# Post-LN layer kernel: tensor-engine order of short products, hand-over of normalise and low-key work between Vector and Pool, and extra clock-keeping matmuls at start-up

A Trainium2 kernel in raw Bass, reviewed for correctness before it was run.

## The reference

~~~python
import numpy as np
import jax
import jax.numpy as jnp
def _softmax(x, axis=-1):
    return jax.nn.softmax(x, axis=axis)
def _gelu(x):
    return jax.nn.gelu(x, approximate=True)
def _silu(x):
    return jax.nn.silu(x)
def _sigmoid(x):
    return jax.nn.sigmoid(x)
def _layernorm(x, axis=-1, eps=1e-05):
    m = jnp.mean(x, axis=axis, keepdims=True)
    v = jnp.var(x, axis=axis, keepdims=True)
    return (x - m) / jnp.sqrt(v + eps)
def _scatter_add(tgt, idx, src, axis=0):
    return tgt.at[idx].add(src)
def _segment_sum(src, seg, n):
    return jax.ops.segment_sum(src, seg, n)
kernel_name = 'mk_seq_postln_d1_jaxref_r8_ff2d49'
def setup_inputs(seed: int=0):
    np.random.seed(seed)
    _w = jnp.asarray
    def _L0_attn_setup():
        import jax, jax.numpy as jnp
        import numpy as np
        B, S, D = (2, 256, 256)
        H, G = (16, 4)
        HD = D // H
        KV = HD * G
        key = jax.random.key(seed)
        ks = jax.random.split(key, 5)
        scale = 1.0 / np.sqrt(D)
        return {'x': jax.random.normal(ks[0], (B, S, D), dtype=jnp.float32), 'Wqkv': jax.random.normal(ks[1], (D, D + 2 * KV), dtype=jnp.float32) * scale, 'bqkv': jax.random.normal(ks[2], (D + 2 * KV,), dtype=jnp.float32) * 0.01, 'Wout': jax.random.normal(ks[3], (D, D), dtype=jnp.float32) * scale, 'bout': jax.random.normal(ks[4], (D,), dtype=jnp.float32) * 0.01}
    _L0_attn_in = _L0_attn_setup()
    def _L0_ffn_setup():
        import jax, jax.numpy as jnp
        import numpy as np
        GROUP_SIZE = 64
        def ternary_quant(w_fp32, g=GROUP_SIZE):
            w = w_fp32.astype(jnp.bfloat16)
            w_g = w.reshape(-1, g)
            scale = jnp.clip(jnp.mean(jnp.abs(w_g), axis=-1, keepdims=True), 1e-08, None)
            q = jnp.clip(jnp.round(w_g / scale), -1, 1)
            w_hat = (q * scale).reshape(w.shape)
            return w + jax.lax.stop_gradient(w_hat - w)
        def rms_norm(x):
            eps = jnp.finfo(x.dtype).eps.astype(jnp.float32)
            xf = x.astype(jnp.float32)
            inv = jax.lax.rsqrt(jnp.mean(xf * xf, axis=-1, keepdims=True) + eps)
            return (xf * inv).astype(x.dtype)
        key = jax.random.key(seed)
        k1, k2, k3 = jax.random.split(key, 3)
        B, S, D = (2, 256, 256)
        H = 4 * D
        x = jax.random.normal(k1, (B, S, D), dtype=jnp.float32).astype(jnp.bfloat16)
        w_gate_up = jax.random.normal(k2, (2 * H, D), dtype=jnp.float32) * 0.02
        w_proj = jax.random.normal(k3, (D, H), dtype=jnp.float32) * 0.02
        return {'x': x, 'w_gate_up': w_gate_up, 'w_proj': w_proj}
    _L0_ffn_in = _L0_ffn_setup()
    _d = {'L0_attn_x': _L0_attn_in['x'], 'L0_attn_Wqkv': _L0_attn_in['Wqkv'], 'L0_attn_bqkv': _L0_attn_in['bqkv'], 'L0_attn_Wout': _L0_attn_in['Wout'], 'L0_attn_bout': _L0_attn_in['bout'], 'L0_ffn_w_gate_up': _L0_ffn_in['w_gate_up'], 'L0_ffn_w_proj': _L0_ffn_in['w_proj']}
    _x0 = _d['L0_attn_x']
    _d['L0_attn_x'] = jax.random.normal(jax.random.fold_in(jax.random.key(seed), 1), (16, 256, 256), dtype=_x0.dtype)
    del _x0
    return _d
def reference(L0_attn_x, L0_attn_Wqkv, L0_attn_bqkv, L0_attn_Wout, L0_attn_bout, L0_ffn_w_gate_up, L0_ffn_w_proj):
    def _L0_attn_ref(x, Wqkv, bqkv, Wout, bout):
        import jax, jax.numpy as jnp
        import numpy as np
        B, S, D = (2, 256, 256)
        H, G = (16, 4)
        HD = D // H
        KV = HD * G
        b, s, _ = x.shape
        qkv = x @ Wqkv + bqkv
        q, k, v = jnp.split(qkv, [D, D + KV], axis=-1)
        q = q.reshape(b, s, H, HD)
        k = jnp.tile(k.reshape(b, s, G, HD), (1, 1, H // G, 1))
        v = jnp.tile(v.reshape(b, s, G, HD), (1, 1, H // G, 1))
        scores = jnp.einsum('bqhd,bkhd->bhqk', q, k) / HD
        prob = jax.nn.softmax(scores, axis=-1)
        out = jnp.einsum('bhqk,bkhd->bqhd', prob, v).reshape(b, s, D)
        return out @ Wout + bout
    def _L0_ffn_ref(x, w_gate_up, w_proj):
        import jax, jax.numpy as jnp
        import numpy as np
        GROUP_SIZE = 64
        def ternary_quant(w_fp32, g=GROUP_SIZE):
            w = w_fp32.astype(jnp.bfloat16)
            w_g = w.reshape(-1, g)
            scale = jnp.clip(jnp.mean(jnp.abs(w_g), axis=-1, keepdims=True), 1e-08, None)
            q = jnp.clip(jnp.round(w_g / scale), -1, 1)
            w_hat = (q * scale).reshape(w.shape)
            return w + jax.lax.stop_gradient(w_hat - w)
        def rms_norm(x):
            eps = jnp.finfo(x.dtype).eps.astype(jnp.float32)
            xf = x.astype(jnp.float32)
            inv = jax.lax.rsqrt(jnp.mean(xf * xf, axis=-1, keepdims=True) + eps)
            return (xf * inv).astype(x.dtype)
        wq_gu = ternary_quant(w_gate_up)
        gu = jnp.einsum('bsd,hd->bsh', x, wq_gu)
        gate, up = jnp.split(gu, 2, axis=-1)
        h = jax.nn.silu(gate) * up
        hn = rms_norm(h)
        wq_p = ternary_quant(w_proj)
        return jnp.einsum('bsh,dh->bsd', hn, wq_p)
    x = L0_attn_x
    x = _layernorm(x + _L0_attn_ref(x, L0_attn_Wqkv, L0_attn_bqkv, L0_attn_Wout, L0_attn_bout), axis=-1)
    x = _layernorm(x + _L0_ffn_ref(x, L0_ffn_w_gate_up, L0_ffn_w_proj), axis=-1)
    return x
_drawn_inputs = setup_inputs
def setup_inputs(seed=0):
    import zlib
    import numpy as np
    out = dict(_drawn_inputs(seed))
    spreads = {}
    factors = {'L0_attn_bqkv': 5.485, 'L0_attn_bout': 5.462}
    for name, (base, spread) in spreads.items():
        noise = np.random.default_rng([zlib.crc32(name.encode()), seed]).standard_normal(out[name].shape)
        drawn = base * np.exp(spread * noise) if base else spread * noise
        out[name] = jnp.asarray(drawn.astype(out[name].dtype))
    for name, factor in factors.items():
        out[name] = (out[name] * factor).astype(out[name].dtype)
    return out
~~~

## The kernel before

This version passed the check below.

Parts that the change does not touch are left out, as marked.

~~~python
from contextlib import ExitStack
import concourse.bass as bass
from concourse import mybir
ALU = mybir.AluOpType
ACT = mybir.ActivationFunctionType
AX = mybir.AxisListType
F32 = mybir.dt.float32
F32R = mybir.dt.float32r
BF16 = mybir.dt.bfloat16
P = 128
B, S, D = 16, 256, 256
H, G, HD = 16, 4, 16
KV = G * HD
F = 4 * D
TT = S // P
DT = D // P
FT = F // P
Q_GROUP = 64
BLOCK = 32
LN_EPS = 1e-5
RMS_EPS = 2.0 ** -23
SLOTS = 8
LOAD_X = 0
X_T = 1
PROJ_Q = 2
PROJ_K = 4
SAVE_Q = 2
STACK_QK = 3
STACK_REST = 8
MAX0 = 9
PROJ_V = 7
SHIFT_T = (13, 17)
EXP0 = 15
PV0 = 16
PV_NORM = (20, 24)
PV_BACK = (21, 25)
LOAD_RES = 22
ADD_BOUT = 24
PROJ_O = 26
# ... lines 40 to 43 left out
Y_COPY = 40
TWO_BANKS = SLOTS * (B - 1) + EXP0 + SLOTS
SUM_SQ = 40
LN2_STATS = 42
LN2_APPLY = 48
STORE = 50
X_HIGH = 1
Q_COPY = 2
Q_LOW = 2
V_COPY = 7
SHIFT_SPLIT = (13, 17)
O_ADD = 26
RSTD1 = 27
X1_HIGH = 29
X1_LOW = 30
GATE0 = 31
H0 = 31
H_HIGH0 = 32
H_LOW0 = 32
MEAN_SQ = 40
INV = 40
RSTD2 = 44
SHORT_ORDER = ("max0", "q", "max1", "sq", "k", "shift0", "o", "shift1", "v", "x", "x1")
SHORT_OFFSET = {"v": PROJ_V, "x": X_T, "q": PROJ_Q, "shift0": SHIFT_T[0], "shift1": SHIFT_T[1],
                "o": PROJ_O, "k": PROJ_K, "x1": X1_T, "sq": SUM_SQ}
SHORT_USES = [(m, name) for m in range(SLOTS) for name in SHORT_ORDER
              if name not in SHORT_OFFSET or SHORT_OFFSET[name] % SLOTS == m]
BANK_TABLE = {0: {"max0": 2, "max1": 1, "sq": 0},
              1: {"max0": 0, "max1": 2, "x": 0, "shift1": 1},
              2: {"max0": 2, "max1": 0, "q": 1, "o": 2},
              3: {"max0": 2, "max1": 1},
              4: {"max0": 0, "max1": 2, "k": 1},
              5: {"max0": 2, "max1": 1, "shift0": 0, "x1": 2},
              6: {"max0": 0, "max1": 1},
              7: {"max0": 0, "max1": 1, "v": 0}}
BANK = {(m, name): BANK_TABLE[m][name] for m, name in SHORT_USES}
W_READ = (1, 2, 3, 5, 8, 10, 12, 14, 16, 18, 20, 22)
W_MAKE = 1
W_TURN = (5, 8, 9, 10, 12, 14, 16, 18, 20, 22, 24, 26)
W_LATER = 9
CLOCK_FROM, CLOCK_TO = 2, 30
W_POOL_FROM = 4
LAST = SLOTS * B + STORE
LATE = SLOTS * (B + 1)
LOOP_FROM, BODY = 64, 2 * SLOTS
LOOPS = (SLOTS * B - LOOP_FROM) // BODY
def first_head(c):
    return 8 * (c // 4) + c % 4
def quadrant(g, i):
    return 2 * (g % 2) + i
class Step:
    def __init__(self, b, s, it):
        self.b, self.s, self.it = b, s, it
        self.par = b % 2
    def count(self, per, extra):
        v = per * self.b + extra
        assert self.it is None or v > 0
        return v if self.it is None else self.it * (2 * per) + v
    def count2(self, per, extra):
        v = per * (self.b // 2) + extra
        assert self.it is None or v > 0
        return v if self.it is None else self.it * per + v
    def seq(self):
        return self.b if self.it is None else self.it * 2 + self.b
class Slot:
    def __init__(self, t, it=None):
        self.t, self.it = t, it
    def once(self, offset):
        if (self.t - offset) % SLOTS:
            return None
        return self.chunk(offset)
    def chunk(self, offset):
        b, s = divmod(self.t - offset, SLOTS)
        if self.it is None and not 0 <= b < B:
            return None
        return Step(b, s, self.it)
def wait(eng, sem, value):
    if isinstance(value, int):
        if value > 0:
            eng.wait_ge(sem, value)
    else:
        eng.wait_ge(sem, value)
def run_slots(eng, slot):
    for t in range(LOOP_FROM):
        slot(Slot(t))
    with eng.Fori(0, LOOPS) as it:
        for t in range(BODY):
            slot(Slot(LOOP_FROM + t, it))
    for t in range(LOOP_FROM + BODY * LOOPS, LAST):
        slot(Slot(t))
def keys(n):
    if n.it is None and n.t == PROJ_Q:
        return Step(0, 0, None)
    st = n.once(PROJ_K)
    return st if st and (st.it is not None or st.b) else None
def late(n):
    return n.it is None and n.t >= LATE
def sums_on_dve(st):
    return st.it is None and st.b == B - 1
def previous_use(slot, position, uses):
    for back in range(slot.t + 1):
        earlier = Slot(slot.t - back, slot.it)
        for use in sorted(uses, key=lambda u: -u[1]):
            st = earlier.once(use[0])
            if st and (back or use[1] < position):
                return st, use
    return None
def postln_layer(nc, x, Wqkv, bqkv, Wout, bout, w_gate_up, w_proj, out):
    ctx = ExitStack()
    with ctx:
        def sb(name, shape, dt=F32):
            return ctx.enter_context(nc.sbuf_tensor(name, shape, dt))
        def ps(name, shape, dt=F32):
            return ctx.enter_context(nc.psum_tensor(name, shape, dt))
        def sem(name):
            return ctx.enter_context(nc.semaphore(name))
        NGU = 2 * F // P
        wgu_raw = sb("wgu_raw", [P, NGU, D])
        wp_raw = sb("wp_raw", [P, DT, F])
        PW = 2 * D
        PG = PW // Q_GROUP
# ... lines 165 to 170 left out
        w_half = sb("w_half", [P, PG], BF16)
        wguT = sb("wguT", [P, DT, 2 * F], F32R)
        wpT = sb("wpT", [P, FT, D], F32R)
        wqkv = sb("wqkv", [P, DT, D + 2 * KV])
# ... lines 175 to 191 left out
        q_dram = nc.dram_tensor("q_dram", [2, 2, D, S], F32)
        k_dram = nc.dram_tensor("k_dram", [2, 2, KV, S], F32)
        SROWS = 4 * HD
        PAD = SROWS + 1
        XROWS = PAD + 2
# ... lines 197 to 202 left out
        NB = S // BLOCK
# ... lines 204 to 283 left out
        for r in range(0, NGU, 2):
            pieces.append((wgu_raw[:, r:r + 2, :],
                           w_gate_up.rearrange("(t p) d -> p t d", p=P)[:, r:r + 2, :], [a * D + k * P for k in range(DT) for a in range(2)],
                           wguT[:, :, r * P:(r + 2) * P]))
        for k in range(0, FT, 2):
            pieces.append((wp_raw[:, :, k * P:(k + 2) * P],
                           w_proj.rearrange("(t p) d -> p t d", p=P)[:, :, k * P:(k + 2) * P], [r * 2 * P + a * P for a in range(2) for r in range(DT)],
                           wpT[:, k:k + 2, :]))
        turn_banks = (ffn_ps, down_ps)
        def alternate(n, st):
            return n.it is None and n.t >= TWO_BANKS and st.s % 2 == 1
        def gate_up_bank(n, st, half):
            return exp_ps[:, half, 0:S] if alternate(n, st) else ffn_ps[:, half, :]
        def piece(n, later):
            return W_READ.index(n.t - later) if n.it is None and n.t - later in W_READ else None
        def turned_piece(n, later):
            return W_TURN.index(n.t - later) if n.it is None and n.t - later in W_TURN else None
        def w_dve_count(c):
            return 3 * min(c, W_POOL_FROM) + max(c - W_POOL_FROM, 0)
        def w_pool_count(c):
            return 2 * min(c, W_POOL_FROM) + 4 * max(c - W_POOL_FROM, 0)
        block = ctx.enter_context(nc.Block())
        @block.sync
        def _(sp):
            sp.dma_start(xn[:, 0], x[0].rearrange("(t p) d -> p t d", p=P)).then_inc(x_loaded[0], 16)
            sp.dma_start(xn[:, 1], x[1].rearrange("(t p) d -> p t d", p=P)).then_inc(x_loaded[1], 16)
            for c in range(W_LATER):
                sp.dma_start(pieces[c][0], pieces[c][1]).then_inc(w_loaded[c], 16)
            def sp_wait(semaphore, value):
                wait(sp, semaphore, value)
                if not isinstance(value, int):
                    sp.sem_inc(sp_waited, 1)
            def stack_queries(st, half):
                for c in range(4):
                    sp.dma_start(
                        q_st[c * HD:(c + 1) * HD, st.par, half * H // 2:(half + 1) * H // 2].bitcast(F32),
                        q_dram[st.par, c // 2, half * D // 2:(half + 1) * D // 2].rearrange("(h d) t -> d h t", d=HD)
                    ).then_inc(q_stacked[half][st.par], 16)
            def stack_keys(st):
                sp_wait(k_saved[st.par], st.count2(16, 16))
                for c in range(4):
                    sp.dma_start(
                        k_st[c * HD:(c + 1) * HD, st.par].bitcast(F32),
                        k_dram[st.par, c % 2].rearrange("(g d) t -> d g t", d=HD)).then_inc(k_stacked[st.par], 16)
            def slot(n):
                if st := keys(n):
                    sp_wait(k_lo, st.count(1, 1))
                    sp_wait(k_stacked[st.par], st.count2(64, 0))
                    sp.dma_start(k_dram[st.par].rearrange("a p t -> p a t"), k_p[:].bitcast(F32)
                                 ).then_inc(k_saved[st.par], 16)
                if st := n.once(LOAD_RES):
# ... lines 335 to 345 left out
                if n.it is None and n.t == STACK_QK + 1:
                    for g in range(G):
                        for i in range(2):
                            at, row = BLOCK * quadrant(g, i) + HD * (g // 2), HD * (g + 4 * i)
                            sp.dma_start(wo[at:at + HD], Wout.rearrange("(h r) n -> r h n", h=2)[row:row + HD]
                                         ).then_inc(wo_loaded, 16)
                    sp.dma_start(bo[:], bout.partition_broadcast(P)).then_inc(wo_loaded, 16)
                    for c in range(W_LATER, len(pieces)):
                        sp.dma_start(pieces[c][0], pieces[c][1]).then_inc(w_loaded[c], 16)
# ... lines 355 to 383 left out
        def _(pe):
            def products(dst, lhs, rhs, start=True, stop=True):
                pairs = list(zip(lhs, rhs))
                for i, (a, b) in enumerate(pairs):
# ... lines 388 to 390 left out
            def turn_weights(c):
# ... lines 392 to 395 left out
                for i, at in enumerate(pieces[c][2]):
                    last = pe.transpose(turn_banks[c % 2][:].rearrange("p a b -> p (a b)").bitcast(BF16)[:, i * P:(i + 1) * P],
                                        flat[:, at:at + P], ident_bf[:])
                last.then_inc(w_tr, 1)
            released_by = {"v": (v_copied, 1, 1), "x": (xT_copied, 1, 1), "q": (q_read, 1, 1), "shift0": (shift_split, 2, 1),
                           "shift1": (shift_split, 2, 2),
# ... lines 402 to 404 left out
            for (m, name), bank in BANK.items():
# ... lines 406 to 410 left out
                short_users[bank].append(use)
            def use_short(n, name):
                if found := previous_use(n, SHORT_ORDER.index(name), short_users[BANK[n.t % SLOTS, name]]):
                    st, (_, _, released, per, extra) = found
                    wait(pe, released, st.count(per, extra))
                return short(n, name)
            def max_scores(n, st, i):
                if i == 0 and st.s == 0:
                    wait(pe, k_stacked[st.par], st.count2(64, 64))
# ... lines 420 to 423 left out
                for t in range(TT):
                    last = pe.matmul(bank[:, t * S:(t + 1) * S], q_st[0:PAD, st.par, head, t * P:(t + 1) * P],
                                     k_st[0:PAD, st.par, st.s % 4, :], start=True, stop=True)
                last.then_inc(max_scored, 1)
            def exp_scores(st):
                wait(pe, shift_loaded[st.s // 4], st.count(32, 32))
                wait(pe, exp_done, st.count(8, st.s))
                for t in range(TT):
                    last = pe.matmul(exp_ps[:, t, :], k_st[:, st.par, st.s % 4, t * P:(t + 1) * P],
                                     q_st[:, st.par, first_head(st.s):first_head(st.s) + 5:4, :], start=True, stop=True)
                last.then_inc(exp_scored, 1)
            def gate_up(n, st):
                wait(pe, x1T_hi, st.count(1, 1))
# ... lines 437 to 441 left out
                for a in range(2):
                    if a:
                        wait(pe, x1T_lo, st.count(1, 1))
                    for half in range(2):
                        c = half * F + st.s * P
                        first = a == 0 and (half == 0 or alternate(n, st))
                        for k in range(DT):
                            last = pe.matmul(gate_up_bank(n, st, half), wguT[:, k, c:c + P], x1T[a][:, st.par, k, :],
                                             start=first and k == 0, stop=a == 1 and k == DT - 1,
                                             skip_group_check=True)
                last.then_inc(ffn_made, 1)
            def down(st):
                wait(pe, h_lo, st.count(8, st.s + 1))
# ... lines 455 to 457 left out
                for t in range(TT):
                    for a in range(2):
                        last = pe.matmul(down_ps[:, t, :], h_p[a][:, st.s % 4, t * P:(t + 1) * P], wpT[:, st.s, :],
                                         start=(st.s == 0 and t == 0 and a == 0), stop=(st.s == FT - 1 and a == 1),
                                         skip_group_check=True)
                last.then_inc(down_done, 1)
            def times_v(st):
                wait(pe, exp_done, st.count(8, st.s + 1))
# ... lines 466 to 468 left out
                for t in range(TT):
                    for s in (st.s - 1, st.s):
                        for i in range(2):
                            r = 32 * quadrant(s % 4, i)
                            last = pe.matmul(pv_ps[r:r + 32, s % 4 // 2, :], v_ones[:, st.par, t, s % 4, :],
                                             probs[:, s % 4, t, i, :], start=(t == 0), stop=(t == TT - 1),
                                             tile_position=(0, r))
                last.then_inc(pv_done, 1)
            def turn(bank, src, done):
                for i, blk in enumerate(src):
                    last = pe.transpose(bank[:, i * P:(i + 1) * P], blk, ident[:])
                last.then_inc(done, 1)
            def turn_maxima(bank, st, half):
                wait(pe, max_taken, st.count(16, 8 * half + 8))
                pe.transpose(bank[0:H * TT // 2, 0:P], row_max[:, st.par, half * H:(half + 1) * H], ident[:]
                             ).then_inc(shift_turned, 1)
            def keep_clock(n, count):
                if n.it is not None or not CLOCK_FROM <= n.t < CLOCK_TO:
                    return
                turned = sum(at < n.t for at in W_TURN)
# ... lines 489 to 491 left out
                    pe.matmul(turn_banks[turned % 2][:, 0, 0:P], ident[:], ident[:], start=True, stop=True)
            def slot(n):
                if st := n.chunk(FFN0):
                    gate_up(n, st)
                if st := n.chunk(MAX0):
                    if st.it is None and st.b == 0 and st.s == 0:
                        pe.wait_ge(k_ones, 1)
                        pe.wait_ge(q_zeros[0], 1)
                        pe.wait_ge(q_zeros[1], 1)
                    max_scores(n, st, 0)
                if st := n.chunk(EXP0):
                    exp_scores(st)
                if st := n.once(PROJ_Q):
                    bank = use_short(n, "q")
                    wait(pe, xT_copied, st.count(1, 1))
                    if st.it is None and st.b == 0:
                        pe.wait_ge(wqkv_loaded, 16)
                    for m in range(DT):
                        last = products(bank[:, m * S:(m + 1) * S], [wqkv[:, k, m * P:(m + 1) * P] for k in range(DT)],
                                        [xT[:, k, :] for k in range(DT)])
                    last.then_inc(q_made, 1)
                if st := n.chunk(MAX0):
                    max_scores(n, st, 1)
                if (st := n.chunk(PV0)) and st.s % 2:
                    times_v(st)
                if st := n.once(SUM_SQ):
                    bank = use_short(n, "sq")
                    wait(pe, h_summed, st.count(FT - 1, FT - 1))
                    for t in range(TT):
                        last = pe.matmul(bank[:, t:t + 1], sq_sum[:, st.par, t * P:(t + 1) * P], ones[:],
                                         start=True, stop=True)
                    last.then_inc(sq_summed, 1)
                if st := keys(n):
                    bank = use_short(n, "k") if n.t > PROJ_Q else short(n, "k")
                    last = products(bank[:, 0:S], [wqkv[:, k, D:] for k in range(DT)],
                                    [xT[:, k, :] for k in range(DT)])
                    last.then_inc(k_made, 1)
                if st := n.once(SHIFT_T[0]):
                    bank = use_short(n, "shift0")
                    turn_maxima(bank, st, 0)
                if st := n.once(PROJ_O):
                    bank = use_short(n, "o")
                    wait(pe, att_turned, st.count(2, 2))
                    if st.it is None and st.b == 0:
                        pe.wait_ge(wo_loaded, 16 * (2 * G + 1))
                    for t in range(TT):
                        last = products(bank[:, t * D:(t + 1) * D], [attT[:, m, t * P:(t + 1) * P] for m in range(DT)],
                                        [wo[:, m, :] for m in range(DT)])
                    last.then_inc(o_made, 1)
                if st := n.once(SHIFT_T[1]):
                    bank = use_short(n, "shift1")
                    turn_maxima(bank, st, 1)
                keep_clock(n, 2)
                if st := n.once(PROJ_V):
                    bank = use_short(n, "v")
                    wait(pe, k_copied, st.count(1, 1))
                    turn(bank, [kv_f[:, t * P:(t + 1) * P] for t in range(TT)], v_made)
                keep_clock(n, 2)
                if st := n.chunk(DOWN0):
                    down(st)
                if st := n.once(X_T):
                    bank = use_short(n, "x")
                    wait(pe, x_loaded[st.par], st.count2(16, 16))
                    turn(bank, [xn[:, st.par, t, k * P:(k + 1) * P] for k in range(DT) for t in range(TT)], xT_made)
                if (c := turned_piece(n, 0)) is not None:
                    turn_weights(c)
                if st := n.once(X1_T):
                    bank = use_short(n, "x1")
                    wait(pe, x1_done, st.count(TT, TT))
                    turn(bank, [x1[:, st.par, t, k * P:(k + 1) * P] for k in range(DT) for t in range(TT)], x1_turned)
            run_slots(pe, slot)
        @block.scalar
        def _(act):
            act.dma_start(wqkv[:], Wqkv.rearrange("(t p) n -> p t n", p=P)).then_inc(wqkv_loaded, 16)
            with nc.allow_non_contiguous_dma("bias columns"):
                act.dma_start(bq[:], bqkv[0:D].rearrange("(t p) -> p t", p=P)).then_inc(bias_loaded, 16)
                act.dma_start(bkv[:], bqkv[D:].rearrange("(p o) -> p o", o=1)).then_inc(bias_loaded, 16)
            def read_weights(c):
                raw = pieces[c][0]
# ... lines 571 to 582 left out
            def slot(n):
                if st := n.chunk(FFN0):
                    wait(act, ffn_made, st.count(8, st.s + 1))
                    wait(act, gated_done, st.count(8, st.s - 1))
# ... lines 587 to 606 left out
                if st := n.once(Q_COPY):
                    if st.it is None and st.b == 0:
                        act.wait_ge(bias_loaded, 16 * 2)
                        act.activation(bq_s[:], bq[:], ACT.Identity, scale=1.0 / HD).then_inc(bq_scaled, 1)
                        act.wait_ge(bq_scaled, 1)
                    wait(act, q_made, st.count(1, 1))
                    wait(act, q_lo, st.count(1, 0))
                    for m in range(DT):
                        last = act.activation(q_f[:, m, :], short(n, "q")[:, m * S:(m + 1) * S], ACT.Identity,
                                              bias=bq_s[:, m:m + 1], scale=1.0 / HD)
                    last.then_inc(q_read, 1)
                    if st.it is not None or st.b > 0:
                        wait(act, q_saved[1 - st.par], Step(st.b - 1, 0, st.it).count2(16, 16))
                    wait(act, q_read, st.count(1, 1))
                    high(q_p[:, 0], q_f[:]).then_inc(q_copied, 1)
                if st := keys(n):
                    wait(act, k_made, st.count(1, 1))
                    wait(act, k_lo, st.count(1, 0))
                    wait(act, v_made, st.count(1, 0))
                    if st.it is not None or st.b > 0:
                        wait(act, k_saved[1 - st.par], Step(st.b - 1, 0, st.it).count2(16, 16))
                    act.activation(kv_f[:], short(n, "k")[:, 0:S], ACT.Identity, bias=bkv[:, 0:1])
                    act.activation(k_p[:, 0, :], short(n, "k")[0:KV, 0:S], ACT.Identity, bias=bkv[0:KV, 0:1]
                                   ).then_inc(k_copied, 1)
                if st := n.chunk(H_HIGH0):
                    wait(act, h_done, st.count(8, st.s + 1))
# ... lines 633 to 643 left out
                if st := n.once(X1_HIGH):
                    wait(act, x1_turned, st.count(1, 1))
                    wait(act, ffn_made, st.count(8, -8))
                    high(x1T[0][:, st.par], both(n, "x1")).then_inc(x1T_hi, 1)
                if st := n.once(Y_COPY):
                    wait(act, down_done, st.count(8, 8))
# ... lines 650 to 659 left out
        def _(dve):
            dve.memset(k_st[SROWS:XROWS].bitcast(F32), 1.0).then_inc(k_ones, 1)
            dve.memset(q_st[SROWS:PAD, 0].bitcast(F32), 0.0).then_inc(q_zeros[0], 1)
            def low(dst, src, hi):
                return dve.tensor_tensor(dst, src, hi.bitcast(F32), ALU.subtract)
            def both(n, name):
# ... lines 666 to 673 left out
            def shift_rows(n, st, half):
                src = short(n, f"shift{half}")[0:H * TT // 2, 0:P]
                hi, lo = shift_p[half]
                wait(dve, shift_turned, st.count(2, half + 1))
                wait(dve, shift_loaded[half], st.count(32, 0))
                dve.tensor_scalar(hi[:], src, -1.0, None, ALU.mult).then_inc(shift_hi, 1)
                wait(dve, shift_hi, st.count(2, half + 1))
                dve.scalar_tensor_tensor(lo[:], src, -1.0, hi[:].bitcast(F32), ALU.mult, ALU.subtract
                                         ).then_inc(shift_split, 1)
            def x1_low(n, st):
                wait(dve, x1T_hi, st.count(1, 1))
                low(x1T[1][:, st.par], both(n, "x1"), x1T[0][:, st.par]).then_inc(x1T_lo, 1)
            def tern_weights(c):
                dve.wait_ge(w_act, 3 * c + 3)
                dve.tensor_reduce(w_sum[:], w_abs[:, c % 2], AX.X, ALU.add).then_inc(w_red, 1)
                dve.wait_ge(w_red, 3 * c + 1)
                dve.tensor_scalar(w_scale[:, c % 2], w_sum[:], 1.0 / Q_GROUP, 1e-8, ALU.mult, ALU.max).then_inc(w_red, 1)
                dve.wait_ge(w_red, 3 * c + 2)
                dve.tensor_scalar(w_half[:], w_scale[:, c % 2], 0.5, None, ALU.mult).then_inc(w_red, 1)
                dve.wait_ge(w_red, 3 * c + 3)
                if c >= 4:
                    dve.wait_ge(w_tr, c - 3)
                half = w_half[:].unsqueeze(2).broadcast_to([P, PG, Q_GROUP])
                scale = w_scale[:, c % 2].unsqueeze(2).broadcast_to([P, PG, Q_GROUP])
                hat = w_hat[:, c % 4]
                dve.tensor_tensor(hat, w_abs[:, c % 2], half, ALU.is_gt).then_inc(w_dve, 1)
                if c < W_POOL_FROM:
                    dve.wait_ge(w_dve, 3 * c + 1)
                    dve.tensor_tensor(hat, hat, scale, ALU.mult).then_inc(w_dve, 1)
                    dve.wait_ge(w_dve, 3 * c + 2)
                    dve.tensor_tensor(hat, hat, w_sign[:, c % 2], ALU.mult).then_inc(w_dve, 1)
            def slot(n):
                if st := n.chunk(MAX0):
                    take_maximum(n, st, 0)
                if st := n.once(LN2_STATS):
# ... lines 709 to 711 left out
                    for t in range(TT):
                        dve.scalar_tensor_tensor(r2[:, t, :], y_sb[:, t, :], inv[:, t:t + 1], x1[:, st.par, t, :],
                                                 ALU.mult, ALU.add).then_inc(r2_done, 1)
                    for t in range(TT):
                        wait(dve, r2_done, st.count(TT, t + 1))
# ... lines 717 to 723 left out
                if st := n.chunk(GATE0):
                    wait(dve, tanh_done, st.count(8, st.s + 1))
                    dve.scalar_tensor_tensor(gated[:, st.s % 2, :], tanh[:, st.s % 2, :], 1.0, gate_up_bank(n, st, 1),
                                             ALU.add, ALU.mult).then_inc(gated_done, 1)
                if st := n.chunk(H0):
                    wait(dve, gated_done, st.count(8, st.s + 1))
# ... lines 730 to 733 left out
                if st := n.once(SHIFT_SPLIT[0]):
                    shift_rows(n, st, 0)
                if (st := n.chunk(H_LOW0)) and st.s and sums_on_dve(st):
                    wait(dve, h_squared, st.count(8, st.s + 1))
                    wait(dve, h_summed, st.count(FT - 1, st.s - 1))
                    dve.tensor_tensor(sq_sum[:, st.par, :], sq_sum[:, st.par, :], h_sq[:, st.s % 2, :], ALU.add
                                      ).then_inc(h_summed, 1)
                if (st := n.once(X1_LOW)) and not late(n):
                    x1_low(n, st)
                if st := n.chunk(MAX0):
                    take_maximum(n, st, 1)
                if (c := piece(n, W_MAKE)) is not None:
                    tern_weights(c)
                if st := n.once(SHIFT_SPLIT[1]):
                    shift_rows(n, st, 1)
                if st := n.once(MEAN_SQ):
                    wait(dve, sq_summed, st.count(1, 1))
                    dve.tensor_scalar(ms[:], short(n, "sq")[:, 0:TT], 1.0 / F, 4.0 * RMS_EPS, ALU.mult, ALU.add
                                      ).then_inc(ms_done, 1)
                for half in range(2):
                    if st := n.once(PV_NORM[half]):
                        wait(dve, pv_done, st.count(4, 2 * half + 2))
                        wait(dve, att_done, st.count(2, half))
                        dve.transpose(pvT[:], pv_ps[:].rearrange("p g t -> p (g t)")).then_inc(pv_turned, 1)
                        wait(dve, pv_turned, st.count(2, half + 1))
                        dve.reciprocal(den_r[:], pvT[:].rearrange("p (n e) -> p n e", e=BLOCK)[:, :, HD]
                                       ).then_inc(den_done, 1)
                    if st := n.once(PV_BACK[half]):
                        wait(dve, att_done, st.count(2, half + 1))
                        wait(dve, o_made, st.count(1, 0))
                        dve.transpose(attT[:, half, :], attB[:]).then_inc(att_turned, 1)
                if st := n.once(V_COPY):
                    wait(dve, v_made, st.count(1, 1))
                    wait(dve, pv_done, st.count(4, -4))
                    v = short(n, "v")[:, 0:TT * P].rearrange("p (t r g d) -> p t r g d", t=TT, r=2, g=G)
                    for t in range(TT):
                        last = dve.tensor_copy(v_ones[:, st.par, t, :, 0:HD], v[:, t, 1])
                    last.then_inc(v_copied, 1)
                if st := n.once(O_ADD):
                    wait(dve, o_made, st.count(1, 1))
                    wait(dve, bout_added, st.count(1, 1))
                    wait(dve, x1_done, st.count(TT, 0))
                    dve.tensor_tensor(r1[:], both(n, "o"), res[:, st.par], ALU.add).then_inc(r1_done, 1)
# ... lines 777 to 785 left out
        def _(pool):
# ... lines 787 to 792 left out
            pool.wait_ge(consts_made, 1)
            pool.affine_select(out=ident[:], in_=ident[:], compare_op=ALU.not_equal, fill=1.0, base=0,
                               pattern=[[-1, P]], channel_multiplier=1).then_inc(consts_made, 1)
            pool.wait_ge(consts_made, 2)
            pool.tensor_copy(ident_bf[:], ident[:]).then_inc(consts_made, 1)
            pool.wait_ge(consts_made, 3)
            pool.memset(q_st[SROWS:PAD, 1].bitcast(F32), 0.0).then_inc(q_zeros[1], 1)
            pool.wait_ge(q_zeros[1], 1)
            def rsqrt(dst, src, done):
                pool.tensor_tensor(dst, src, minus_half[:], ALU.pow).then_inc(done, 1)
            def slot(n):
                for half in range(2):
                    if st := n.once(PV_BACK[half]):
                        wait(pool, den_done, st.count(2, half + 1))
                        wait(pool, att_turned, st.count(2, half))
                        pool.tensor_tensor(
                            attB[:].rearrange("p (b g d) -> p g b d", b=NB, g=2),
                            pvT[:].rearrange("p (g b e) -> p g b e", g=2, b=NB)[:, :, :, 0:HD],
                            den_r[:].rearrange("p (g b) -> p g b", g=2).unsqueeze(3).broadcast_to([P, 2, NB, HD]),
                            ALU.mult).then_inc(att_done, 1)
                if st := n.chunk(H_LOW0):
                    wait(pool, h_hi, st.count(8, st.s + 1))
                    wait(pool, down_done, st.count(8, st.s - 3))
                    pool.tensor_tensor(h_p[1][:, st.s % 4, :], h_f[:, st.s % 2, :],
                                       h_p[0][:, st.s % 4, :].bitcast(F32), ALU.subtract).then_inc(h_lo, 1)
                    if st.s and not sums_on_dve(st):
                        wait(pool, h_squared, st.count(8, st.s + 1))
                        wait(pool, h_summed, st.count(FT - 1, st.s - 1))
                        pool.tensor_tensor(sq_sum[:, st.par, :], sq_sum[:, st.par, :], h_sq[:, st.s % 2, :], ALU.add
                                           ).then_inc(h_summed, 1)
                if st := n.once(RSTD1):
                    wait(pool, var1_done, st.count(TT, TT))
                    pool.tensor_tensor(ve1[:], mv1[:, :, 1], ln_eps[:], ALU.add).then_inc(ve1_done, 1)
                    wait(pool, ve1_done, st.count(1, 1))
                    rsqrt(rstd1[:], ve1[:], rstd1_done)
                    wait(pool, rstd1_done, st.count(1, 1))
                    pool.tensor_tensor(mean1[:], mv1[:, :, 0], minus_one[:], ALU.mult).then_inc(mean1_done, 1)
                    wait(pool, mean1_done, st.count(1, 1))
                    pool.tensor_tensor(shift1[:], mean1[:], rstd1[:], ALU.mult).then_inc(shift1_done, 1)
                if st := n.once(INV):
                    wait(pool, ms_done, st.count(1, 1))
                    rsqrt(inv[:], ms[:], inv_done)
                if st := n.once(Q_LOW):
                    wait(pool, q_copied, st.count(1, 1))
                    pool.tensor_tensor(q_p[:, 1], q_f[:], q_p[:, 0].bitcast(F32), ALU.subtract).then_inc(q_lo, 1)
                if st := keys(n):
                    wait(pool, k_copied, st.count(1, 1))
                    pool.tensor_tensor(k_p[:, 1, :], kv_f[0:KV, :], k_p[:, 0, :].bitcast(F32), ALU.subtract
                                       ).then_inc(k_lo, 1)
                if (c := piece(n, W_MAKE)) is not None:
                    pool.wait_ge(w_dve, w_dve_count(c + 1))
                    hat = w_hat[:, c % 4]
                    if c >= W_POOL_FROM:
                        scale = w_scale[:, c % 2].unsqueeze(2).broadcast_to([P, PG, Q_GROUP])
                        pool.tensor_tensor(hat, hat, scale, ALU.mult).then_inc(w_pool, 1)
                        pool.wait_ge(w_pool, w_pool_count(c) + 1)
                        pool.tensor_tensor(hat, hat, w_sign[:, c % 2], ALU.mult).then_inc(w_pool, 1)
                        pool.wait_ge(w_pool, w_pool_count(c) + 2)
                    pool.tensor_tensor(hat, hat, w_bf[:, c % 2], ALU.subtract).then_inc(w_pool, 1)
                    pool.wait_ge(w_pool, w_pool_count(c + 1) - 1)
                    pool.tensor_tensor(hat, hat, w_bf[:, c % 2], ALU.add).then_inc(w_pool, 1)
                if st := n.once(RSTD2):
# ... lines 855 to 858 left out
                    wait(pool, rstd2_done, st.count(1, 1))
                    pool.tensor_tensor(mean2[:], mv2[:, :, 0], minus_one[:], ALU.mult).then_inc(mean2_done, 1)
                    wait(pool, mean2_done, st.count(1, 1))
                    pool.tensor_tensor(shift2[:], mean2[:], rstd2[:], ALU.mult).then_inc(shift2_done, 1)
                if st := n.once(ADD_BOUT):
                    if st.it is None and st.b == 0:
                        pool.wait_ge(wo_loaded, 16 * (2 * G + 1))
                    wait(pool, res_loaded[st.par], st.count2(16, 16))
                    for t in range(TT):
                        last = pool.tensor_tensor(res[:, st.par, t, :], res[:, st.par, t, :], bo[:], ALU.add)
                    last.then_inc(bout_added, 1)
            run_slots(pool, slot)
_INS = ["L0_attn_x", "L0_attn_Wqkv", "L0_attn_bqkv", "L0_attn_Wout", "L0_attn_bout", "L0_ffn_w_gate_up",
        "L0_ffn_w_proj"]
def kernel(**inputs):
# ... lines 874 to 879 left out
    for name in _INS:
        a = _np.ascontiguousarray(inputs[name])
        arrays[f"in_{name}_dram"] = a
        args.append(nc.dram_tensor(f"in_{name}_dram", a.shape, _mybir.dt.from_np(a.dtype), kind="ExternalInput").ap())
    out = nc.dram_tensor("out_0_dram", (B, S, D), _mybir.dt.float32, kind="ExternalOutput").ap()
# ... lines 885 to 888 left out
~~~

## The change

The change shortens the start and end of the pipeline. On TensorE the second half of the score maxima goes ahead of the query projection, the output projection moves up behind it, and `SHORT_ORDER` is rewritten to match. For the first two batches and the last one, the attention normalise runs on VectorE directly after the reciprocal; for the first three batches the low half of the keys is also made there, which takes Pool off the critical path. At slot 8 a run of 18 dummy matmuls keeps the PE clock up while TensorE waits for the first stacked queries and keys.

~~~diff
--- before.py
+++ after.py
@@ -62,9 +62,9 @@
 H_LOW0 = 32
 MEAN_SQ = 40
 INV = 40
 RSTD2 = 44
-SHORT_ORDER = ("max0", "q", "max1", "sq", "k", "shift0", "o", "shift1", "v", "x", "x1")
+SHORT_ORDER = ("max0", "max1", "q", "o", "sq", "k", "shift0", "shift1", "v", "x", "x1")
 SHORT_OFFSET = {"v": PROJ_V, "x": X_T, "q": PROJ_Q, "shift0": SHIFT_T[0], "shift1": SHIFT_T[1],
                 "o": PROJ_O, "k": PROJ_K, "x1": X1_T, "sq": SUM_SQ}
 SHORT_USES = [(m, name) for m in range(SLOTS) for name in SHORT_ORDER
               if name not in SHORT_OFFSET or SHORT_OFFSET[name] % SLOTS == m]
@@ -81,8 +81,9 @@
 W_MAKE = 1
 W_TURN = (5, 8, 9, 10, 12, 14, 16, 18, 20, 22, 24, 26)
 W_LATER = 9
 CLOCK_FROM, CLOCK_TO = 2, 30
+CLOCK_WAIT, CLOCK_LONG = 8, 18
 W_POOL_FROM = 4
 LAST = SLOTS * B + STORE
 LATE = SLOTS * (B + 1)
 LOOP_FROM, BODY = 64, 2 * SLOTS
@@ -139,8 +140,12 @@
 def late(n):
     return n.it is None and n.t >= LATE
 def sums_on_dve(st):
     return st.it is None and st.b == B - 1
+def product_on_pool(st):
+    return st.it is not None or 2 <= st.b < B - 1
+def low_keys_on_pool(st):
+    return st.it is not None or st.b >= 3
 def previous_use(slot, position, uses):
     for back in range(slot.t + 1):
         earlier = Slot(slot.t - back, slot.it)
         for use in sorted(uses, key=lambda u: -u[1]):
@@ -301,8 +306,14 @@
         def w_dve_count(c):
             return 3 * min(c, W_POOL_FROM) + max(c - W_POOL_FROM, 0)
         def w_pool_count(c):
             return 2 * min(c, W_POOL_FROM) + 4 * max(c - W_POOL_FROM, 0)
+        def normalised(eng):
+            return eng.tensor_tensor(
+                attB[:].rearrange("p (b g d) -> p g b d", b=NB, g=2),
+                pvT[:].rearrange("p (g b e) -> p g b e", g=2, b=NB)[:, :, :, 0:HD],
+                den_r[:].rearrange("p (g b) -> p g b", g=2).unsqueeze(3).broadcast_to([P, 2, NB, HD]),
+                ALU.mult).then_inc(att_done, 1)
         block = ctx.enter_context(nc.Block())
         @block.sync
         def _(sp):
             sp.dma_start(xn[:, 0], x[0].rearrange("(t p) d -> p t d", p=P)).then_inc(x_loaded[0], 16)
@@ -500,8 +511,10 @@
                         pe.wait_ge(q_zeros[1], 1)
                     max_scores(n, st, 0)
                 if st := n.chunk(EXP0):
                     exp_scores(st)
+                if st := n.chunk(MAX0):
+                    max_scores(n, st, 1)
                 if st := n.once(PROJ_Q):
                     bank = use_short(n, "q")
                     wait(pe, xT_copied, st.count(1, 1))
                     if st.it is None and st.b == 0:
@@ -509,10 +522,17 @@
                     for m in range(DT):
                         last = products(bank[:, m * S:(m + 1) * S], [wqkv[:, k, m * P:(m + 1) * P] for k in range(DT)],
                                         [xT[:, k, :] for k in range(DT)])
                     last.then_inc(q_made, 1)
-                if st := n.chunk(MAX0):
-                    max_scores(n, st, 1)
+                if st := n.once(PROJ_O):
+                    bank = use_short(n, "o")
+                    wait(pe, att_turned, st.count(2, 2))
+                    if st.it is None and st.b == 0:
+                        pe.wait_ge(wo_loaded, 16 * (2 * G + 1))
+                    for t in range(TT):
+                        last = products(bank[:, t * D:(t + 1) * D], [attT[:, m, t * P:(t + 1) * P] for m in range(DT)],
+                                        [wo[:, m, :] for m in range(DT)])
+                    last.then_inc(o_made, 1)
                 if (st := n.chunk(PV0)) and st.s % 2:
                     times_v(st)
                 if st := n.once(SUM_SQ):
                     bank = use_short(n, "sq")
@@ -528,17 +548,8 @@
                     last.then_inc(k_made, 1)
                 if st := n.once(SHIFT_T[0]):
                     bank = use_short(n, "shift0")
                     turn_maxima(bank, st, 0)
-                if st := n.once(PROJ_O):
-                    bank = use_short(n, "o")
-                    wait(pe, att_turned, st.count(2, 2))
-                    if st.it is None and st.b == 0:
-                        pe.wait_ge(wo_loaded, 16 * (2 * G + 1))
-                    for t in range(TT):
-                        last = products(bank[:, t * D:(t + 1) * D], [attT[:, m, t * P:(t + 1) * P] for m in range(DT)],
-                                        [wo[:, m, :] for m in range(DT)])
-                    last.then_inc(o_made, 1)
                 if st := n.once(SHIFT_T[1]):
                     bank = use_short(n, "shift1")
                     turn_maxima(bank, st, 1)
                 keep_clock(n, 2)
@@ -554,8 +565,10 @@
                     wait(pe, x_loaded[st.par], st.count2(16, 16))
                     turn(bank, [xn[:, st.par, t, k * P:(k + 1) * P] for k in range(DT) for t in range(TT)], xT_made)
                 if (c := turned_piece(n, 0)) is not None:
                     turn_weights(c)
+                if n.it is None and n.t == CLOCK_WAIT:
+                    keep_clock(n, CLOCK_LONG)
                 if st := n.once(X1_T):
                     bank = use_short(n, "x1")
                     wait(pe, x1_done, st.count(TT, TT))
                     turn(bank, [x1[:, st.par, t, k * P:(k + 1) * P] for k in range(DT) for t in range(TT)], x1_turned)
@@ -682,8 +695,12 @@
                                          ).then_inc(shift_split, 1)
             def x1_low(n, st):
                 wait(dve, x1T_hi, st.count(1, 1))
                 low(x1T[1][:, st.par], both(n, "x1"), x1T[0][:, st.par]).then_inc(x1T_lo, 1)
+            def turn_attention(st, half):
+                wait(dve, att_done, st.count(2, half + 1))
+                wait(dve, o_made, st.count(1, 0))
+                dve.transpose(attT[:, half, :], attB[:]).then_inc(att_turned, 1)
             def tern_weights(c):
                 dve.wait_ge(w_act, 3 * c + 3)
                 dve.tensor_reduce(w_sum[:], w_abs[:, c % 2], AX.X, ALU.add).then_inc(w_red, 1)
                 dve.wait_ge(w_red, 3 * c + 1)
@@ -757,12 +774,18 @@
                         dve.transpose(pvT[:], pv_ps[:].rearrange("p g t -> p (g t)")).then_inc(pv_turned, 1)
                         wait(dve, pv_turned, st.count(2, half + 1))
                         dve.reciprocal(den_r[:], pvT[:].rearrange("p (n e) -> p n e", e=BLOCK)[:, :, HD]
                                        ).then_inc(den_done, 1)
-                    if st := n.once(PV_BACK[half]):
-                        wait(dve, att_done, st.count(2, half + 1))
-                        wait(dve, o_made, st.count(1, 0))
-                        dve.transpose(attT[:, half, :], attB[:]).then_inc(att_turned, 1)
+                        if not product_on_pool(st):
+                            wait(dve, den_done, st.count(2, half + 1))
+                            wait(dve, att_turned, st.count(2, half))
+                            normalised(dve)
+                            turn_attention(st, half)
+                    if (st := n.once(PV_BACK[half])) and product_on_pool(st):
+                        turn_attention(st, half)
+                if (st := keys(n)) and not low_keys_on_pool(st):
+                    wait(dve, k_copied, st.count(1, 1))
+                    low(k_p[:, 1, :], kv_f[0:KV, :], k_p[:, 0, :]).then_inc(k_lo, 1)
                 if st := n.once(V_COPY):
                     wait(dve, v_made, st.count(1, 1))
                     wait(dve, pv_done, st.count(4, -4))
                     v = short(n, "v")[:, 0:TT * P].rearrange("p (t r g d) -> p t r g d", t=TT, r=2, g=G)
@@ -801,16 +824,12 @@
             def rsqrt(dst, src, done):
                 pool.tensor_tensor(dst, src, minus_half[:], ALU.pow).then_inc(done, 1)
             def slot(n):
                 for half in range(2):
-                    if st := n.once(PV_BACK[half]):
+                    if (st := n.once(PV_BACK[half])) and product_on_pool(st):
                         wait(pool, den_done, st.count(2, half + 1))
                         wait(pool, att_turned, st.count(2, half))
-                        pool.tensor_tensor(
-                            attB[:].rearrange("p (b g d) -> p g b d", b=NB, g=2),
-                            pvT[:].rearrange("p (g b e) -> p g b e", g=2, b=NB)[:, :, :, 0:HD],
-                            den_r[:].rearrange("p (g b) -> p g b", g=2).unsqueeze(3).broadcast_to([P, 2, NB, HD]),
-                            ALU.mult).then_inc(att_done, 1)
+                        normalised(pool)
                 if st := n.chunk(H_LOW0):
                     wait(pool, h_hi, st.count(8, st.s + 1))
                     wait(pool, down_done, st.count(8, st.s - 3))
                     pool.tensor_tensor(h_p[1][:, st.s % 4, :], h_f[:, st.s % 2, :],
@@ -834,9 +853,9 @@
                     rsqrt(inv[:], ms[:], inv_done)
                 if st := n.once(Q_LOW):
                     wait(pool, q_copied, st.count(1, 1))
                     pool.tensor_tensor(q_p[:, 1], q_f[:], q_p[:, 0].bitcast(F32), ALU.subtract).then_inc(q_lo, 1)
-                if st := keys(n):
+                if (st := keys(n)) and low_keys_on_pool(st):
                     wait(pool, k_copied, st.count(1, 1))
                     pool.tensor_tensor(k_p[:, 1, :], kv_f[0:KV, :], k_p[:, 0, :].bitcast(F32), ALU.subtract
                                        ).then_inc(k_lo, 1)
                 if (c := piece(n, W_MAKE)) is not None:
~~~

## The check

The check is the build for the chip, then a run in the instruction-level simulator with its race detector on. The run must end, and the outputs must be finite and agree with the reference within bounds. The ways it can end:

A. it passes
B. a data race: two accesses to the same memory (SBUF, PSUM or DRAM) that nothing orders, a PSUM bank conflict among them
C. a semaphore race: a wait that different increments can meet, or an increment or clear that is not ordered with a wait and can change what the wait sees
D. deadlock or hang: instructions wait on each other for ever, whether the build finds the cycle, the simulator stops, or the run times out
E. NaN or inf turns up in an output or on the way
F. wrong values: finite, but they differ from the reference by more than the check allows
G. a read of memory that was never written or still holds another tile's data, or an access out of bounds
H. the build refuses the kernel: no space, an operand or instruction that the hardware rules do not allow, or a check of the builder such as low-precision accumulation
I. the chip stops the program with an error

## The review, before the run

**Short banks after the reorder.** The PE slot now runs max0, exp, max1, q, o, pv, sq, k, shift0, shift1, v, x, x1, which agrees with the new `SHORT_ORDER`. The row that matters is m=2, `{"max0": 2, "max1": 0, "q": 1, "o": 2}`.
- max1 takes bank 0 after x of m=1 and waits for `xT_copied`, which q in the same slot needed already.
- q takes bank 1 after shift1 of m=1, through `shift_split`.
- o takes bank 2 after max0 of the same slot, through `max_taken`; VectorE takes max0 first in its slot.
- At m=3, max0 follows o and max1 follows q.

No wait points to a later slot, so this part is safe.

**Normalise on VectorE.** b=0, 1 and 15 use VectorE; all loop trips and b=2..14 use Pool.
- Each half still gives one `att_done` and one `att_turned`.
- `attB` is guarded by `att_turned` at 2b+half, and `attT` by `o_made` at b.
- At the handover to Pool (b=2, slot 37), Pool waits for `att_turned` ≥ 4, which follows VectorE's fourth `att_done`.
- At the handover back (b=15), VectorE has already waited for `att_done` 30.

The increments of the two engines are therefore ordered. The operands are those of the Pool instruction, and all start at partition 0.

**Low keys on VectorE.** b=0, 1, 2 fall at slots 2, 12 and 20.
- VectorE waits for `k_copied`, and ACT has waited for `k_saved` and `k_lo` before rewriting `k_p` and `kv_f`.
- Pool's first `k_lo` (b=3) follows `k_copied` 4, which follows `k_lo` 3.
- VectorE at slot 20 needs only PE and ACT work up to that slot, so no cycle appears.

**Clock matmuls at slot 8.** This place deserves the least trust. The new call stands after the weight transposes:

`if (c := turned_piece(n, 0)) is not None: turn_weights(c)`
`if n.it is None and n.t == CLOCK_WAIT: keep_clock(n, CLOCK_LONG)`

`W_TURN` is (5, 8, 9, ...), so slot 8 is itself a turn slot. `turned_piece` gives c=1, and `turn_weights(1)` writes `turn_banks[1 % 2]`, which is `down_ps`. It then raises `w_tr` to 2.

`keep_clock` computes `turned = sum(at < n.t for at in W_TURN)`. At n.t=8 the strict comparison counts only slot 5, so turned=1. Its matmuls go to `turn_banks[turned % 2][:, 0, 0:P]`, again `down_ps`.

The two older calls stand before `turn_weights` in the slot. There, `turned % 2` names the bank about to be filled, which holds nothing live once piece turned-2 is copied. After `turn_weights(1)` the same formula names the bank just filled.

The byte ranges overlap. Piece 1 puts four 128-column bf16 blocks at bytes 0..1023 per partition. The dummy output is 128 fp32 columns, bytes 0..511, so blocks 0 and 1 are overwritten with an identity.

The copy into `wguT` can start only after `w_tr` reaches 2. The 18 matmuls follow that increment in PE's own stream. Ordering them after the copy would need PE to wait for piece 1's copy. Three lines of `keep_clock` are not shown, but a wait based on `turned` can cover piece 0 at most.

The copy and the matmuls are thus unordered accesses to the same PSUM bytes. The Trainium skill's PSUM page also makes any TensorE write beside another engine's read in one bank and quadrant a collision. If no detector ran, the copy could pick up identity bits as gate/up weights and the values would be wrong; the race report comes first.

**Other.** No new buffer, dtype or DMA is introduced, and the numerics of the moved operations are unchanged. Nothing reads unwritten memory.

Chances: A 6%, B 86%, C 2%, D 1%, E 0.5%, F 3%, G 0.5%, H 0.5%, I 0.5%.

Forecast: B.

## The result

The version failed with a data race.

~~~text
PsumBankConflict: PSUM bank conflict (core 0): Activation READ(down_ps) and the earlier PE WRITE(down_ps) both use PSUM bank 3, partitions 0-31, and nothing orders them: the earlier instruction is PE instruction #66 and engine Activation is only synchronized with PE instructions through #48. Two engines may not access one 2048-byte PSUM bank within the same 32-partition quadrant at the same time, reads included and whether or not their bytes overlap (here partitions 0-127 on PE and 0-127 on Activation): the bank is one single-ported RAM per partition and the hardware does not arbitrate. On trn2 the NEFF runs to completion and NRT reports TRAINIUM_NC_ERROR_TYPE_PSUM_COLLISION (NRT_EXEC_COMPLETED_WITH_ERR, code 1004), a colliding read can return corrupted data and a colliding Activation or DVE write is mostly dropped; measured for every pairing of a PE write, an Activation read or write and a DVE read or write in one block, clean across quadrants and across banks. Order the two with a semaphore wait, or put them on different banks. (neuron-cc's scheduler fences such pairs, in a pass concourse does not run; Tile serializes the accesses to each PSUM bank.)
Prior Instruction I-602 :  PE Matmult out=[dt.float32@down_ps_set:[[512, 128], [1, 128]]] in=[dt.float32@ident_set:[[128, 128], [1, 128]], dt.float32@ident_set:[[128, 128], [1, 128]]] start_tensor_calc=True stop_tensor_calc=True tile_size=(128, 128) tile_position=(0, 0) 
Current Instruction I-4039 : ACT Activation wait:S[w_tr]>=2 out=[dt.float32r@wguT_set+256:[[4096, 128], [2048, 2], [1, 256]]] in=[dt.bfloat16@down_ps_set:[[1024, 128], [1, 512]], 0, 1, 0] func=ActivationFunctionType.Identity  update:S[w_ev]++1
~~~

## The repair

A later version passed the same check. Against the failing version:

~~~diff
--- before.py
+++ after.py
@@ -561,19 +561,21 @@
                 if st := n.chunk(DOWN0):
                     down(st)
                 if st := n.once(X_T):
                     bank = use_short(n, "x")
                     wait(pe, x_loaded[st.par], st.count2(16, 16))
                     turn(bank, [xn[:, st.par, t, k * P:(k + 1) * P] for k in range(DT) for t in range(TT)], xT_made)
                 if (c := turned_piece(n, 0)) is not None:
                     turn_weights(c)
                 if n.it is None and n.t == CLOCK_WAIT:
-                    keep_clock(n, CLOCK_LONG)
+                    pe.wait_ge(w_ev, 1)
+                    for _ in range(CLOCK_LONG):
+                        pe.matmul(turn_banks[0][:, 0, 0:P], ident[:], ident[:], start=True, stop=True)
                 if st := n.once(X1_T):
                     bank = use_short(n, "x1")
                     wait(pe, x1_done, st.count(TT, TT))
                     turn(bank, [x1[:, st.par, t, k * P:(k + 1) * P] for k in range(DT) for t in range(TT)], x1_turned)
             run_slots(pe, slot)
         @block.scalar
         def _(act):
             act.dma_start(wqkv[:], Wqkv.rearrange("(t p) n -> p t n", p=P)).then_inc(wqkv_loaded, 16)
             with nc.allow_non_contiguous_dma("bias columns"):
~~~

## Why

**The fault.** The new call stands behind the weight transposes in PE's slot:

`if (c := turned_piece(n, 0)) is not None: turn_weights(c)`
`if n.it is None and n.t == CLOCK_WAIT: keep_clock(n, CLOCK_LONG)`

`CLOCK_WAIT` is 8, and `W_TURN` begins 5, 8, 9. Slot 8 is therefore a turn slot. `turned_piece` returns 1, and `turn_weights(1)` transposes into `turn_banks[1 % 2]`, which is `down_ps`. Its last transpose raises `w_tr` to 2.

Next, `keep_clock` picks a bank with `turned = sum(at < n.t for at in W_TURN)`. At slot 8 the strict comparison counts only 5, so `turned` is 1 and `turn_banks[turned % 2]` is `down_ps` again. The two older calls come before `turn_weights` in the slot, where this index names the bank about to be filled. Called after it, the same index names the bank just filled.

ACT copies piece 1 out once `w_tr` is 2. The 18 dummy matmuls come after that increment in PE's stream, and nothing orders them with the copy.

**The message.**
- The ACT instruction waits for `S[w_tr]>=2` and writes `wguT_set+256`. Piece 1 has r=2, so its columns start at 2·128 = 256. This is the copy of piece 1.
- The PE instruction is a matmul of `ident_set` by `ident_set` into `down_ps_set`, the form of the line in `keep_clock`.
- ACT is synchronised with PE through #48, and the conflicting write is #66. The difference is 18, which equals `CLOCK_LONG`. That fits #48 being the last transpose of piece 1 and #66 the last dummy matmul. Calls in slots 6 and 7, and the older ones in slot 8, also choose `down_ps`, but they precede `w_tr` = 2.
- The copy reads 512 bf16 values, bytes 0..1023 of each partition. The matmul writes 128 fp32 columns, bytes 0..511. Besides sharing a bank, the matmuls overwrite half of the piece.

**The repair.** It changes two things, the bank and the wait.
- The target is now `turn_banks[0]`, which is `ffn_ps`. The run no longer touches the bank holding piece 1, so the reported pair of accesses is gone.
- `pe.wait_ge(w_ev, 1)` orders the run behind the copy of piece 0, which `turn_weights(0)` had put into `ffn_ps` in slot 5. The printed ACT copy raises `w_ev` by one, so a value of 1 should mean that piece 0 is out. The next transposes into `ffn_ps`, piece 2 in slot 9, are on PE too and follow in program order.

No cycle arises from the new wait. PE's transposes for piece 0 are in slot 5, ahead of the wait in slot 8, and the later version ran to its end. The place of the copy in ACT's stream is not printed.

This cures the fault: the overwrite itself is removed, and the matmuls still run at the same place in the slot. The explicit `for` loop replaces the call so that the bank can be named; it also drops whatever wait the left-out lines of `keep_clock` hold.

The changed `SHORT_ORDER`, the moved output projection, and the normalise and low-key work on VectorE are untouched by the repair. The version that keeps them passed, so they were not the cause.

**Not settled.** Three lines of `keep_clock` are left out. Whatever wait they hold did not order this pair, but its count is not known. Whether the repair's wait is strictly needed, or the change of bank alone would do, was not run. Nor was any comparison of output values for the failing version.

## On a chip

Yes, it could do harm, depending on timing. The Trainium skill's PSUM page says a TensorE write beside a ScalarE read in one bank and quadrant raises a collision error with status 1004 and mostly returns wrong data to the reader. Even without overlap in time, the code lets identity values overwrite bytes 0..511 of piece 1 before ACT copies it into `wguT`.

## The review in hindsight

The review was right and named the exact pair. The deciding step was to evaluate the bank index at its new place with numbers: "At n.t=8 the strict comparison counts only slot 5, so turned=1." Setting this beside `turn_weights(1)` writing `turn_banks[1 % 2]` showed both on `down_ps`. It then checked that the 18 matmuls follow the `w_tr` increment, which leaves the copy unordered with them.

The byte ranges it worked out, 0..1023 and 0..511, match the operands in the message. Its clearing of the reorder and of the engine hand-overs is borne out by the repaired version, which keeps them and passed.

One sentence rests on inference: "a wait based on `turned` can cover piece 0 at most" speaks about lines that are left out. The run shows only that no such wait ordered this pair.

## What to carry to other kernels

When a helper works out a buffer from the position in a schedule, evaluate its index again at every new call site. A strict comparison that names the free bank before a producer in the slot names the full one after it. Filler work such as clock-keeping matmuls writes real PSUM, so it needs an ordering against the last reader of its bank like any other write. A producer's own later instructions, issued after the semaphore increment that releases the reader, are not ordered with that reader by that increment.
